# A change to a kernel

A Trainium2 kernel in Tile for eight cores. Each change is traced through the code before it is run; then its result is given, and at the end why.

## The inputs

From the reference program:

~~~python
kernel_name = 'mk_flamingo_gated_d2_seqx_r4_d7c4d1'
~~~

The reference program's inputs, by name, type and shape, before any split over the cores:

~~~text
x: bfloat16 [4, 1024, 256]
ctx_768: bfloat16 [4, 77, 192]
g_xattn: bfloat16 [2]
g_ffn: bfloat16 [2]
L0_xattn_Wq: bfloat16 [256, 256]
L0_xattn_bq: bfloat16 [256]
L0_xattn_Wk: bfloat16 [192, 256]
L0_xattn_bk: bfloat16 [256]
L0_xattn_Wv: bfloat16 [192, 256]
L0_xattn_bv: bfloat16 [256]
L0_ffn_gate_w: bfloat16 [8, 256]
L0_ffn_w1: bfloat16 [8, 512, 256]
L0_ffn_w2: bfloat16 [8, 256, 512]
L0_ffn_w3: bfloat16 [8, 512, 256]
L1_xattn_Wq: bfloat16 [256, 1024]
L1_xattn_Wk: bfloat16 [192, 1024]
L1_xattn_Wv: bfloat16 [192, 1024]
L1_xattn_Wo: bfloat16 [1024, 256]
L1_xattn_bo: bfloat16 [256]
L1_ffn_gate_w: bfloat16 [8, 256]
L1_ffn_w_gate: bfloat16 [8, 1024, 256]
L1_ffn_w_up: bfloat16 [8, 1024, 256]
L1_ffn_w_down: bfloat16 [8, 256, 1024]
~~~

## The kernel

This version passes the check below. Parts that the changes do not touch are left out, as marked.

~~~python
import contextlib
from concourse import bass, mybir
from concourse.kernels.custom_comms.operand import DstId, remote_transfer
from concourse.libnrt import PhysicalAddress, get_dma_mask_from_physical, logical_to_physical_core_id
BF = mybir.dt.bfloat16
F32 = mybir.dt.float32
ALU = mybir.AluOpType
ACTF = mybir.ActivationFunctionType
AX = mybir.AxisListType
GROUP = [list(range(8))]
P = 128
NT = 4
D = 256
LK = 77
HEADS = 16
LEVELS = 5
T = 32
JT = 10
ND = 7
NB = 8 + ND
JL = HEADS * LK - 9 * 128
EPS = 1e-5
def input_shard_spec():
    b = ("core_a", "core_b")
    return {
        "x": (b, "hbm", None),
        "ctx_768": (b, None, None),
        "L1_ffn_w_gate": ("hbm", None, None),
        "L1_ffn_w_up": ("hbm", None, None),
        "L1_ffn_w_down": ("hbm", None, None),
    }
def _route(arm, rank):
    lg = arm.logical
    src = logical_to_physical_core_id(lg, arm.node_id_4, trn_type="TRN2")
    dst = logical_to_physical_core_id(lg - lg % 8 + rank, arm.node_id_4, trn_type="TRN2")
    pa = PhysicalAddress.from_phys(dst)
    mask = get_dma_mask_from_physical(src, dst)
    return DstId(rid=pa.rid, pnc=pa.pnc), [e for e in range(16) if mask >> e & 1]
def _mask(engines):
    return sum(1 << e for e in engines)
def kernel(tc, ins, outs):
    nc = tc.nc
    V, A, G, PE = nc.vector, nc.scalar, nc.gpsimd, nc.tensor
    def full(k):
        t = ins[k]
        return t[tuple(slice(None) for _ in t.shape)]
# ... lines 47 to 54 left out
    ):
        def psA():
            return pa_pool.tile([P, 2, 512], F32, name="psa")
        def psB(dtype=F32):
            return pb_pool.tile([P, 512 if dtype == F32 else 1024], dtype, name="psb", tag="psb")
        bqk = cp.tile([1, 2, D], BF, name="bqk")
        ident = cp.tile([P, P], BF, name="ident")
        identf = cp.tile([P, P], F32, name="identf")
# ... lines 63 to 69 left out
        xb = ap.tile([P, NT, D], BF, name="xb")
        nc.sync.dma_start(out=xb[:], in_=full("x").flatten_outer_dims().rearrange("(n p) d -> p n d", p=P))
        ctx = ap.tile([LK, 192], BF, name="ctx")
        A.dma_start(out=ctx[:], in_=full("ctx_768").flatten_outer_dims())
        def load_c(k, n, eng):
            t = wp.tile([P, 2, n], BF, name=k, tag="wl" if n == 1024 else k, bufs=4 if n == 1024 else 1)
            eng.dma_start(out=t[:96, :, :], in_=ins[k][:, :].rearrange("(c p) h -> p c h", p=96))
            return t
        wk0 = load_c("L0_xattn_Wk", 256, A)
        wq0T = wp.tile([P, 2, D], BF, name="wq0T")
        nc.sync.dma_start_transpose(out=wq0T[:], in_=full("L0_xattn_Wq"))
        xT = ap.tile([P, 2, 512], BF, name="xT")
        nc.sync.dma_start_transpose(out=xT[:], in_=full("x").flatten_outer_dims())
        wv0 = load_c("L0_xattn_Wv", 256, A)
        bv = cp.tile([1, D], BF, name="bv")
        G.dma_start(out=bv[:], in_=full("L0_xattn_bv").unsqueeze(0))
        gin = cp.tile([P, 4], BF, name="gin")
        G.dma_start(out=gin[:, 0:2], in_=full("g_xattn").partition_broadcast(P))
        G.dma_start(out=gin[:, 2:4], in_=full("g_ffn").partition_broadcast(P))
        gws = cp.tile([8, 2, D], BF, name="gws")
        G.dma_start(out=gws[:, 0, :], in_=full("L0_ffn_gate_w"))
        G.dma_start(out=gws[:, 1, :], in_=full("L1_ffn_gate_w"))
        bo = cp.tile([1, D], BF, name="bo")
        G.dma_start(out=bo[:], in_=full("L1_xattn_bo").unsqueeze(0))
        def wbuf(shape, name):
            return bp.tile(shape, BF, name=name, tag="wbuf")
        wk1 = load_c("L1_xattn_Wk", 1024, nc.sync)
        wv1 = load_c("L1_xattn_Wv", 1024, nc.sync)
        wq1T = wp.tile([P, 8, D], BF, name="wq1T", tag="wl", bufs=4)
        nc.sync.dma_start_transpose(out=wq1T[:], in_=full("L1_xattn_Wq"))
        wo1 = wp.tile([P, 8, D], BF, name="wo1", tag="wl", bufs=4)
# ... lines 101 to 104 left out
        ys_d = nc.dram_tensor("ys_scratch", [NB * P, D], BF)
        ysv = ys_d[:, :].rearrange("(b p) d -> p b d", p=P)
# ... lines 107 to 109 left out
        ones = cp.tile([P, P], BF, name="ones")
        V.memset(ones[:], 1.0)
        tri = cp.tile([P, P], BF, name="tri")
        G.affine_select(out=tri[:], in_=ones[:], compare_op=ALU.is_gt, fill=0.0,
                        base=0, pattern=[[1, P]], channel_multiplier=-1)
        iota256 = cp.tile([P, D], F32, name="iota256")
        G.iota(iota256[:], pattern=[[1, D]], base=0, channel_multiplier=0, allow_small_or_imprecise_dtypes=True)
        iob = cp.tile([P, D], BF, name="iob")
        V.tensor_copy(out=iob[:], in_=iota256[:])
        jcol = cp.tile([P, 1], F32, name="jcol")
        pcol = cp.tile([P, 1], F32, name="pcol")
        G.iota(pcol[:], pattern=[[0, 1]], base=0, channel_multiplier=1, allow_small_or_imprecise_dtypes=True)
        sel4 = cp.tile([P, 4], F32, name="sel4")
# ... lines 123 to 125 left out
        blk = cp.tile([P, P], BF, name="blk")
        G.memset(blk[:], 0.0)
        jg = cp.tile([P, 1], F32, name="jg")
# ... lines 129 to 132 left out
        V.tensor_tensor(out=jcol[:], in0=pcol[:], in1=jg[:], op=ALU.subtract)
        onef = cp.tile([P, P], F32, name="onef")
        V.memset(onef[:], 1.0)
        tg = cp.tile([P, 4], F32, name="tg")
        A.activation(out=tg[:], in_=gin[:], func=ACTF.Exp, scale=2.0)
        V.tensor_scalar(out=tg[:], in0=tg[:], scalar1=1.0, scalar2=None, op0=ALU.add)
        V.reciprocal(out=tg[:], in_=tg[:])
        V.tensor_scalar(out=tg[:], in0=tg[:], scalar1=-2.0, scalar2=1.0, op0=ALU.mult, op1=ALU.add)
        pari = cp.tile([P, 2], F32, name="pari")
# ... lines 142 to 144 left out
        qm = cp.tile([P, 2, P], BF, name="qm")
        for k in range(2):
            V.tensor_scalar(out=qm[:, k, :], in0=ones[:], scalar1=pari[:, k:k + 1], scalar2=None, op0=ALU.mult)
        selT = cp.tile([P, HEADS * LK], BF, name="selT")
        hsel = cp.tile([P, JT, HEADS], BF, name="hsel")
# ... lines 150 to 155 left out
        triI = cp.tile([8, 8], BF, name="triI")
        tri8 = cp.tile([8, 8], BF, name="tri8")
        V.tensor_scalar(out=tri8[:], in0=tri[:8, :8], scalar1=128.0, scalar2=None, op0=ALU.mult)
        V.tensor_tensor(out=triI[:], in0=tri[:8, :8], in1=ident[:8, :8], op=ALU.add)
        thr3 = cp.tile([8, 3], F32, name="thr3")
        V.tensor_scalar(out=thr3[:], in0=iota256[:8, 1:4], scalar1=128.0, scalar2=None, op0=ALU.mult)
        dbase = cp.tile([P, 8 + ND], F32, name="dbase")
        V.tensor_scalar(out=dbase[:, 8:8 + ND], in0=iota256[:, 0:ND], scalar1=-128.0, scalar2=-1023.0, op0=ALU.mult, op1=ALU.add)
        V.tensor_scalar(out=dbase[:, 0:8], in0=iota256[:, 0:8], scalar1=-128.0, scalar2=896.0, op0=ALU.mult, op1=ALU.add)
        iob1 = cp.tile([P, P], BF, name="iob1")
        V.tensor_scalar(out=iob1[:], in0=iota256[:, 0:P], scalar1=1.0, scalar2=None, op0=ALU.add)
        ones1 = cp.tile([P, 1], F32, name="ones1")
        V.memset(ones1[:], 1.0)
        mhalf = cp.tile([P, 1], F32, name="mhalf")
        V.memset(mhalf[:], -0.5)
        epsc = cp.tile([P, 1], F32, name="epsc")
        V.memset(epsc[:], EPS)
        def ln_stats(src, tiles, after=None, out=None):
            n = len(tiles)
            st = kp.tile([P, n, 6], F32, name=f"bnst{n}")
            mv = kp.tile([P, n, 2], F32, name=f"bnmv{n}", bufs=4)
            rs = out if out is not None else kp.tile([P, n], F32, name=f"rstd{n}", bufs=4)[:]
            for k, i in enumerate(tiles):
                V.bn_stats(out=st[:, k, :], in_=src[:, i, :])
                V.bn_aggr(out=mv[:, k, :], in_=st[:, k, :])
            with tc.issue_after(after.ins) if after is not None else contextlib.nullcontext():
                A.activation(out=rs, in_=mv[:, :, 1], func=ACTF.Ln, bias=epsc[:])
            A.activation(out=rs, in_=rs, func=ACTF.Exp, scale=-0.5)
            return mv, rs
        def ln_apply(src, i, mv, rs, k, out):
            V.tensor_scalar(out=out, in0=src[:, i, :], scalar1=mv[:, k, 0:1], scalar2=rs[:, k:k + 1],
                            op0=ALU.subtract, op1=ALU.mult)
        dum = cp.tile([P, 1], F32, name="dum")
        A.preload_act_table_set("natural_log_exp_and_others")
        ctxT = ap.tile([P, 2, LK], BF, name="ctxT")
# ... lines 191 to 194 left out
        CK = ((0, 96), (1, 96))
        wmean = kp.tile([P, 2], F32, name="wmean")
        wc = ap.tile([P, 2, D], F32, name="wc")
        wcc = [ap.tile([P, 2, D], BF, name=f"wcc{k}") for k in range(2)]
        wj = kp.tile([P, D], BF, name="wj", bufs=1)
# ... lines 200 to 202 left out
        V.tensor_scalar(out=wmean[:], in0=wmean[:], scalar1=-1.0 / D, scalar2=None, op0=ALU.mult)
# ... lines 204 to 213 left out
        khl = ap.tile([P, 2, 2, LK], BF, name="khl")
        pkv = pk[:, 0:256].rearrange("p (t k) -> p t k", t=2)[:, :, 0:LK]
        V.tensor_copy(out=khl[:, 0], in_=pkv)
        V.tensor_tensor(out=khl[:, 1], in0=pkv, in1=khl[:, 0], op=ALU.subtract)
        pbq = psB()
        for ht in range(2):
            PE.matmul(pbq[:, ht * 128:(ht + 1) * 128], lhsT=bqk[0:1, 0, ht * 128:(ht + 1) * 128], rhs=ones[0:1, :],
                      start=True, stop=True)
        bqr = ap.tile([P, 2, P], BF, name="bqr")
        A.copy(out=bqr[:].rearrange("p t k -> p (t k)"), in_=pbq[:, 0:256])
        pb = psB()
        n = 0
# ... lines 226 to 229 left out
        bbc = ap.tile([P, LK], F32, name="bbc")
        V.tensor_copy(out=bbc[:], in_=pb[:, 0:LK])
        pA = psB()
        for dt in range(2):
            n = 0
            for ht in range(2):
                for w, hl in ((0, 0), (1, 0), (0, 1)):
                    pa_i = PE.matmul(pA[:, dt * 128:dt * 128 + LK], lhsT=wcc[w][:, ht, dt * 128:(dt + 1) * 128],
                              rhs=khl[:, hl, ht, :], start=n == 0, stop=n == 5)
                    n += 1
        Ac = ap.tile([P, 2, LK], F32, name="Ac")
        pAv = pA[:, 0:256].rearrange("p (t k) -> p t k", t=2)[:, :, 0:LK]
        A.copy(out=Ac[:], in_=pAv)
        Ahl = ap.tile([P, 2, 2, LK], BF, name="Ahl")
        V.tensor_copy(out=Ahl[:, 0], in_=pAv)
        ahl_i = V.tensor_tensor(out=Ahl[:, 1], in0=Ac[:], in1=Ahl[:, 0], op=ALU.subtract)
        pv = psB()
        for c, n in CK:
            with tc.issue_after(pa_i.ins):
                PE.matmul(pv[:LK, 0:D], lhsT=ctxT[:n, c, :], rhs=wv0[:n, c, :], start=c == 0, stop=False)
        PE.matmul(pv[:LK, 0:D], lhsT=ones[0:1, 0:LK], rhs=bv[0:1, :], start=False, stop=True)
        vf = ap.tile([LK, D], F32, name="vf")
        A.copy(out=vf[:], in_=pv[:LK, 0:D])
        mv0, rstd0 = ln_stats(xb, range(NT), ctx_i)
        pS = psB()
        lg = ap.tile([P, NT, LK], F32, name="lg")
        nmx = kp.tile([P, NT], F32, name="nmx")
        ex = ap.tile([P, NT, LK], F32, name="ex")
        sm = kp.tile([P, NT], F32, name="sm")
        rs = kp.tile([P, NT], F32, name="rs")
        eT = ap.tile([LK, 512], F32, name="eT")
        acc = ap.tile([P, NT, D], F32, name="acc")
        for i in range(NT):
            n = 0
            for dt in range(2):
                for hl in range(2):
                    PE.matmul(pS[:, i * 128:i * 128 + LK], lhsT=xT[:, dt, i * 128:(i + 1) * 128],
                              rhs=Ahl[:, hl, dt, :], start=n == 0, stop=n == 3)
                    n += 1
            V.scalar_tensor_tensor(out=lg[:, i, :], in0=pS[:, i * 128:i * 128 + LK], scalar=rstd0[:, i:i + 1],
                                   in1=bbc[:], op0=ALU.mult, op1=ALU.add)
            V.tensor_reduce(out=nmx[:, i:i + 1], in_=lg[:, i, :], axis=AX.X, op=ALU.max, negate=True)
            A.activation(out=ex[:, i, :], in_=lg[:, i, :], func=ACTF.Exp, bias=nmx[:, i:i + 1], accum_out=sm[:, i:i + 1])
        gwT = cp.tile([P, 2, 2, 8], F32, name="gwT")
        gwb = cp.tile([P, 2, 2, 8], BF, name="gwb")
        pt = psB(BF)
        for l in range(2):
            for dt in range(2):
                PE.transpose(out=pt[:, (l * 2 + dt) * 8:(l * 2 + dt + 1) * 8], in_=gws[:, l, dt * 128:(dt + 1) * 128],
                             identity=ident[:8, :8])
        V.tensor_copy(out=gwb[:].rearrange("p l t e -> p (l t e)"), in_=pt[:, 0:32])
        pm = psB()
# ... lines 282 to 284 left out
        for l in range(2):
            V.scalar_tensor_tensor(out=gwT[:, l], in0=pm[:, l * 8:(l + 1) * 8].unsqueeze(1).to_broadcast([P, 2, 8]),
                                   scalar=-1.0 / D, in1=gwb[:, l], op0=ALU.mult, op1=ALU.add)
        def gate_raw(pg, i, l, p=None):
            p = psB() if p is None else p
            for dt in range(2):
                PE.transpose(out=p[:, dt * 128:(dt + 1) * 128], in_=acc[:, i, dt * 128:(dt + 1) * 128], identity=identf[:])
            aT = kp.tile([P, 2, 128], F32, name="accT", bufs=3)
            A.copy(out=aT[:].rearrange("p t k -> p (t k)"), in_=p[:, 0:256])
            for dt in range(2):
                PE.matmul(pg[:, i * 8:(i + 1) * 8], lhsT=aT[:, dt, :], rhs=gwT[:, l, dt, :], start=dt == 0, stop=dt == 1)
        xnh = ap.tile([P, NT, D], BF, name="xnh", tag="xh", bufs=1)
        r0 = ap.tile([P, NT], F32, name="r0")
        pe_ = psB()
        for i in range(NT):
            ts = slice(i * 128, (i + 1) * 128)
            PE.transpose(out=pe_[:LK, ts], in_=ex[:, i, :], identity=identf[:])
            A.copy(out=eT[:, ts], in_=pe_[:LK, ts])
            V.reciprocal(out=rs[:, i:i + 1], in_=sm[:, i:i + 1])
            V.tensor_tensor(out=rs[:, i:i + 1], in0=rs[:, i:i + 1], in1=tg[:, 0:1], op=ALU.mult)
        for i in range(NT):
            if i % 2 == 0:
                po2 = psA()
                pg = psB() if i == 0 else pg
            po = po2[:, i % 2, 0:D]
            PE.matmul(po, lhsT=eT[:, i * 128:(i + 1) * 128], rhs=vf[:], start=True, stop=True)
            V.scalar_tensor_tensor(out=acc[:, i, :], in0=po, scalar=rs[:, i:i + 1], in1=xb[:, i, :],
                                   op0=ALU.mult, op1=ALU.add)
            gate_raw(pg, i, 0, po2[:, i % 2, 256:512])
            mv, _ = ln_stats(acc, (i,), out=r0[:, i:i + 1])
            xnh_i = V.tensor_scalar(out=xnh[:, i, :], in0=acc[:, i, :], scalar1=mv[:, 0, 0:1], scalar2=r0[:, i:i + 1],
                                    op0=ALU.subtract, op1=ALU.mult)
        wt = ap.tile([P, 2, NT], F32, name="wt")
        posu = ap.tile([P, NT, 2], mybir.dt.uint32, name="posu")
        val = ap.tile([P, NT, NB + 1], F32, name="val")
        eid = ap.tile([1, ND], mybir.dt.int32, name="eid")
        A.activation(out=dum[:], in_=r0[:, 3:4], func=ACTF.Silu)
        def route():
            gl = ap.tile([P, NT, 8], F32, name="gl")
            V.tensor_tensor(out=gl[:], in0=pg[:, 0:32].rearrange("p (n e) -> p n e", e=8),
                            in1=r0[:].unsqueeze(2).to_broadcast([P, NT, 8]), op=ALU.mult)
            m8 = ap.tile([P, NT, 8], F32, name="m8")
            i8 = ap.tile([P, NT, 8], mybir.dt.uint32, name="i8")
# ... lines 328 to 330 left out
            i8f = ap.tile([P, NT, 2], F32, name="i8f")
            V.tensor_copy(out=i8f[:], in_=i8[:, :, 0:2])
            oh = ap.tile([P, NT, 2, 8], BF, name="oh")
            V.tensor_tensor(out=oh[:], in0=iob[:, 0:8].unsqueeze(1).unsqueeze(1).to_broadcast([P, NT, 2, 8]),
                            in1=i8f[:].unsqueeze(3).to_broadcast([P, NT, 2, 8]), op=ALU.is_equal)
            m = ap.tile([P, NT, 8], BF, name="m")
            V.tensor_tensor(out=m[:], in0=oh[:, :, 0, :], in1=oh[:, :, 1, :], op=ALU.add)
            mf = m[:].rearrange("p n e -> p (n e)")
            pp = psB()
            PE.matmul(pp[:, 0:32], lhsT=tri[:], rhs=mf, start=True, stop=False)
            for s in range(1, NT):
                PE.matmul(pp[:, s * 8:32], lhsT=ones[:], rhs=mf[:, 0:32 - s * 8], start=False, stop=s == NT - 1)
            ppv = pp[:, 0:32].rearrange("p (n e) -> p n e", e=8)
            V.scalar_tensor_tensor(out=val[:, :, 0:8], in0=ppv, scalar=1.0, in1=m[:], op0=ALU.add, op1=ALU.mult)
            yield
            pc = psB()
            for i in range(NT):
                PE.matmul(pc[:8, 0:1], lhsT=m[:, i, :], rhs=ones[:, 0:1], start=i == 0, stop=i == NT - 1)
            nj = kp.tile([8, 3], F32, name="nj", bufs=1)
            nbf = kp.tile([8, 1], F32, name="nbf", bufs=1)
            V.tensor_scalar(out=nj[:], in0=thr3[:], scalar1=pc[:8, 0:1], scalar2=None, op0=ALU.is_lt, op1=ALU.add,
                            accum_out=nbf[:])
            nbb = ap.tile([8, P], BF, name="nbb")
            V.tensor_scalar(out=nbb[:], in0=ones[:8, :], scalar1=nbf[:], scalar2=None, op0=ALU.mult)
            PE.matmul(pc[:, 32:40], lhsT=nbb[:], rhs=tri8[:], start=True, stop=True)
            dl = kp.tile([P, 8], F32, name="dl", bufs=1)
            V.tensor_tensor(out=dl[:], in0=pc[:, 32:40], in1=dbase[:, 0:8], op=ALU.add)
            sh = kp.tile([P, NT, 8], F32, name="sh", bufs=1)
# ... lines 359 to 361 left out
            ps4 = kp.tile([P, NT, 2, 8], F32, name="ps4", bufs=1)
            V.tensor_tensor(out=ps4[:], in0=sh[:].unsqueeze(2).to_broadcast([P, NT, 2, 8]), in1=oh[:], op=ALU.mult)
            psr = kp.tile([P, NT, 2], F32, name="psr", bufs=1)
            V.tensor_reduce(out=psr[:], in_=ps4[:], axis=AX.X, op=ALU.add)
            posf = kp.tile([P, NT, 2], F32, name="posf", bufs=1)
            V.scalar_tensor_tensor(out=posf[:], in0=i8f[:], scalar=128.0, in1=psr[:], op0=ALU.mult, op1=ALU.add)
            V.tensor_copy(out=posu[:], in_=posf[:])
            u = kp.tile([P, 2 * NT, ND], F32, name="u", bufs=1)
            w = kp.tile([P, 2 * NT, ND], F32, name="w", bufs=1)
# ... lines 371 to 377 left out
            cmp = kp.tile([8, ND], BF, name="cmp", bufs=1)
# ... lines 379 to 381 left out
            d12 = kp.tile([P, NT], F32, name="d12")
# ... lines 383 to 388 left out
        kT1 = ap.tile([P, 8, LK], BF, name="kT1")
        vT1 = ap.tile([P, 8, LK], BF, name="vT1")
        A1 = ap.tile([P, 2, HEADS, LK], BF, name="A1")
        vo_d = nc.dram_tensor("vo_scratch", [HEADS, LK, D], BF)
        vo77p = [kp.tile([LK, 8, D], BF, name=f"vo77{q}", tag="aT", bufs=2) for q in range(2)]
        vo77 = [vo77p[q // 2][:, 4 * (q % 2):4 * (q % 2) + 4, :] for q in range(4)]
        vo = ap.tile([P, JT, D], BF, name="vo")
        G.memset(vo[64:128, 9, :], 0.0)
        vflat = vo_d[:, :, :].rearrange("h k d -> (h k) d")
        def pre_kv(wsrc, dst):
            p = psA()
            for it in range(8):
                for c, n in CK:
                    PE.matmul(p[:, it // 4, (it % 4) * 128:(it % 4) * 128 + LK], lhsT=wsrc[:n, c, it * 128:(it + 1) * 128],
                              rhs=ctxT[:n, c, :], start=c == 0, stop=c == 1)
            A.copy(out=dst[:], in_=p[:].rearrange("p b (t k) -> p (b t) k", t=4)[:, :, 0:LK])
        def pre_a1(dt, q):
            for par in range(2):
                p = psB()
                for t in range(2):
                    hh = q * 4 + t * 2 + par
                    lo = par * 64
                    PE.matmul(p[:, t * 128:t * 128 + LK], lhsT=wq1T[lo:lo + 64, hh // 2, dt * 128:(dt + 1) * 128],
                              rhs=kT1[lo:lo + 64, hh // 2, :], start=True, stop=True)
                A.mul(out=A1[:, dt, :, :].rearrange("p (q t r) k -> p q r t k", q=4, t=2)[:, q, par],
                      in_=p[:, 0:256].rearrange("p (t k) -> p t k", t=2)[:, :, 0:LK], mul=0.125)
        def pre_vo(q, wide=False):
            p = psA() if wide else None
            for par in range(2):
                b = p[:, par, :] if wide else psB()[:]
                for t in range(2):
                    hh = q * 4 + t * 2 + par
                    lo = par * 64
                    PE.matmul(b[:LK, t * D:(t + 1) * D], lhsT=vT1[lo:lo + 64, hh // 2, :], rhs=wo1[lo:lo + 64, hh // 2, :],
                              start=True, stop=True)
                if not wide:
                    A.copy(out=vo77[q].rearrange("k (t r) d -> k r t d", t=2)[:, par],
                           in_=b[:LK, :].rearrange("p (t d) -> p t d", t=2))
            if wide:
                A.copy(out=vo77[q].rearrange("k (t r) d -> k r t d", t=2), in_=p[:LK].rearrange("p r (t d) -> p r t d", t=2))
            nc.sync.dma_start(out=vo_d[q * 4:(q + 1) * 4, :, :].rearrange("h k d -> k h d"), in_=vo77[q])
            if q == 3:
                nc.sync.dma_start(out=vo[:, 0:9, :], in_=vflat[0:1152, :].rearrange("(t p) d -> p t d", p=P))
                nc.sync.dma_start(out=vo[:JL, 9, :], in_=vflat[1152:1232, :])
                nc.sync.dma_start(out=vo[JL:JL + 1, 9, :], in_=bo[:])
        pieces = [lambda t=t, q=q: pre_a1(t, q) for t in range(2) for q in range(4)]
        xn2 = ap.tile([P, NT, D], BF, name="xn2", tag="xh", bufs=1)
        xn2T = ap.tile([P, 2, 512], BF, name="xn2T", tag="x2T", bufs=1)
        def ln2(i, after=None):
            st = kp.tile([P, 6], F32, name="st2")
            mv = kp.tile([P, 2], F32, name="mv2", bufs=4)
            rstd = kp.tile([P, 1], F32, name="rstd2", bufs=4)
            V.bn_stats(out=st[:], in_=acc[:, i, :])
            V.bn_aggr(out=mv[:], in_=st[:])
            with tc.issue_after(after.ins):
                A.activation(out=rstd[:], in_=mv[:, 1:2], func=ACTF.Ln, bias=epsc[:])
            A.activation(out=rstd[:], in_=rstd[:], func=ACTF.Exp, scale=-0.5)
            V.tensor_scalar(out=xn2[:, i, :], in0=acc[:, i, :], scalar1=mv[:, 0:1], scalar2=rstd[:],
                            op0=ALU.subtract, op1=ALU.mult)
        pre_kv(wk1, kT1)
        pre_kv(wv1, vT1)
        steps = route()
        next(steps)
        y_d = nc.dram_tensor("y_scratch", [8 * P, D], BF)
        ydv = y_d[:, :].rearrange("(t p) d -> p t d", p=P)
        zt = cp.tile([P, D], BF, name="zt")
        G.memset(zt[:], 0.0)
        nc.sync.dma_start(out=ydv, in_=zt[:].unsqueeze(1).to_broadcast([P, 8, D]))
        ysb = kp.tile([P, 8, D], BF, name="ysb", tag="t4", bufs=4)
        hb = kp.tile([P, 4, 4, P], BF, name="hb", tag="t4", bufs=4)
        ohb = kp.tile([P, 2, 2, NT, P], BF, name="ohb", tag="t4", bufs=4)
        xsT = ap.tile([P, 2, 2, 2, P], BF, name="xsT", tag="xnT", bufs=1)
        def pick(q):
            n = min(2, NB - 2 * q)
            for i in range(NT):
                for k in range(n):
                    V.tensor_scalar(out=ohb[:, q % 2, k, i, :], in0=iob1[:], scalar1=val[:, i, 2 * q + k:2 * q + k + 1],
                                    scalar2=None, op0=ALU.is_equal)
            p = psB()
            for dt in range(2):
                for i in range(NT):
                    PE.matmul(p[:, dt * D:dt * D + n * 128].rearrange("p (k r) -> p k r", k=n),
                              lhsT=xnh[:, i, dt * 128:(dt + 1) * 128], rhs=ohb[:, q % 2, 0:n, i, :],
                              start=i == 0, stop=i == NT - 1)
            A.copy(out=xsT[:, q % 2, :, 0:n, :].rearrange("p t k r -> p t (k r)"),
                   in_=p[:].rearrange("p (t c) -> p t c", t=2)[:, :, 0:n * 128])
        def pick1(k):
            for i in range(NT):
                V.tensor_scalar(out=ohb[:, 0, k, i, :], in0=iob1[:], scalar1=val[:, i, k:k + 1], scalar2=None, op0=ALU.is_equal)
            p = psB()
            for dt in range(2):
                for i in range(NT):
                    PE.matmul(p[:, dt * 128:(dt + 1) * 128], lhsT=xnh[:, i, dt * 128:(dt + 1) * 128],
                              rhs=ohb[:, 0, k, i, :], start=i == 0, stop=i == NT - 1)
            A.copy(out=xsT[:, 0, :, k, :], in_=p[:, 0:D].rearrange("p (t r) -> p t r", t=2))
        eids = {}
        def ups(b):
            if b >= 8:
                eids[b] = nc.values_load(eid[0:1, b - 8:b - 7], engines=[mybir.EngineType.PE], min_val=0, max_val=7,
                                         skip_runtime_bounds_check_because="a count of 8 comparisons, clamped to 7")
            e = eids.get(b, b)
            pp = psA()
            for k, w in enumerate((w1a, w3a)):
                for f in range(4):
                    c = e * 512 + f * 128
                    for dt in range(2):
                        PE.matmul(pp[:, k, f * 128:(f + 1) * 128],
                                  lhsT=w[:, dt, c:c + 128] if b < 8 else w[:, dt, bass.ds(c, 128)],
                                  rhs=xsT[:, (b // 2) % 2, dt, b % 2, :], start=dt == 0, stop=dt == 1)
            s = kp.tile([P, 512], BF, name="s0")
            silu = A.activation(out=s[:], in_=pp[:, 0, :], func=ACTF.Silu)
            V.tensor_tensor(out=hb[:, b % 4].rearrange("p f k -> p (f k)"), in0=pp[:, 1, :], in1=s[:], op=ALU.mult)
            return silu
        def down(b):
            e = eids.get(b, b)
            po = psB()
            for f in range(4):
                PE.matmul(po[:, 0:D], lhsT=hb[:, b % 4, f, :],
                          rhs=w2a[:, f, e * D:(e + 1) * D] if b < 8 else w2a[:, f, bass.ds(e * D, D)],
                          start=f == 0, stop=f == 3)
            A.copy(out=ysb[:, b % 8, :], in_=po[:, 0:D])
            A.dma_start(out=ysv[:, b], in_=ysb[:, b % 8, :])
        for q in range(4):
            pre_vo(q, True)
        pick1(0)
        pick1(1)
        next(steps)
        for b in range(NB):
            if b % 2 == 0 and b + 2 < NB:
                pick(b // 2 + 1)
            silu = ups(b)
            if b:
                down(b - 1)
            if pieces and b > 1:
                pieces.pop(0)()
        nmT = ap.tile([P, 512], BF, name="nmT")
        rts = [ap.tile([P, 256], BF, name=f"rt{k}") for k in range(2)]
        for t in [nmT] + rts:
            G.memset(t[:], 0.0)
        eTs = [kp.tile([P, JT, 256], BF, name="eT1", tag="aT", bufs=2) for _ in range(2)]
        for t in eTs:
            G.memset(t[64:128, 9, :], 1.0)
        with tc.issue_after(silu.ins):
            pre_l = A.preload_act_table_set("natural_log_exp_and_others")
        down(NB - 1)
        yg = kp.tile([P, NT, 2, D], BF, name="yg", tag="t4", bufs=4)
        for i in range(NT):
            for k in range(2):
                gat_i = G.indirect_dma_start(out=yg[:, i, k], out_offset=None, in_=ys_d[:, :],
                                     in_offset=bass.IndirectOffsetOnAxis(ap=posu[:, i, k:k + 1], axis=0))
        wga = wbuf([P, 4, 2, 1024], "wga")
        wua = wbuf([P, 4, 2, 1024], "wua")
        wda = wbuf([P, 4, 8, D], "wda")
        wgT, wuT, wdT = ([t[:, e] for e in range(4)] for t in (wga, wua, wda))
        for e in range(4):
            tr_i = nc.sync.dma_start_transpose(out=wgT[e], in_=ins["L1_ffn_w_gate"][e])
            if e == 0:
                tc.add_manual_dep(tr_i.ins, gat_i.ins.name,
                                  mybir.DependencyInfo(mybir.DependencyClass.Sync, mybir.DependencyReason.DATA),
                                  reason="the gathers of the expert outputs go first")
            nc.sync.dma_start_transpose(out=wuT[e], in_=ins["L1_ffn_w_up"][e])
            nc.sync.dma_start_transpose(out=wdT[e], in_=ins["L1_ffn_w_down"][e])
        tc.no_sync_barrier()
        for i in range(NT):
            for k in range(2):
                V.scalar_tensor_tensor(out=acc[:, i, :], in0=yg[:, i, k, :], scalar=wt[:, k, i:i + 1], in1=acc[:, i, :],
                                       op0=ALU.mult, op1=ALU.add)
            ln2(i, pre_l)
            if i % 2 == 0:
                p = psB(BF)
            for dt in range(2):
                c = (i % 2) * 256 + dt * 128
                PE.transpose(out=p[:, c:c + 128], in_=xn2[:, i, dt * 128:(dt + 1) * 128], identity=ident[:])
            A.copy(out=xn2T[:, :, i * 128:(i + 1) * 128],
                   in_=p[:, (i % 2) * 256:(i % 2 + 1) * 256].rearrange("p (t k) -> p t k", t=2))
        A1f = A1[:].rearrange("p t h k -> p t (h k)")
        def tw(j):
            return 128 if j < 9 else JL
        def row_max(h):
            p = psB(BF)
            for k in range(2):
                i = 2 * h + k
                nm = kp.tile([P, HEADS], BF, name="nm", bufs=4)
                for g in range(2):
                    pp = psA()
                    for u in range(2):
                        for dt in range(2):
                            c = (2 * g + u) * 4 * LK
                            PE.matmul(pp[:, u, 0:4 * LK], lhsT=xn2T[:, dt, i * 128:(i + 1) * 128],
                                      rhs=A1f[:, dt, c:c + 4 * LK], start=dt == 0, stop=dt == 1)
                    V.tensor_reduce(out=nm[:, 8 * g:8 * g + 8].rearrange("p (u h) -> p u h", u=2),
                                    in_=pp[:, :, 0:4 * LK].rearrange("p u (h k) -> p u h k", h=4),
                                    axis=AX.X, op=ALU.max, negate=True)
                PE.transpose(out=p[:HEADS, k * 128:(k + 1) * 128], in_=nm[:], identity=ident[:])
            V.tensor_copy(out=nmT[:HEADS, h * 256:(h + 1) * 256], in_=p[:HEADS, 0:256])
        def exps(h):
            hs = slice(h * 256, (h + 1) * 256)
            for jj in range(5):
                p = psB()
                for q in range(2):
# ... lines 589 to 592 left out
                    for dt in range(2):
                        PE.matmul(o, lhsT=A1f[:, dt, js], rhs=xn2T[:, dt, hs], start=dt == 0, stop=False)
                    PE.matmul(o, lhsT=selT[:, js], rhs=nmT[:, hs], start=False, stop=True)
                if jj < 4:
                    A.activation(out=eTs[h][:, 2 * jj:2 * jj + 2, :].rearrange("p j t -> p (j t)"), in_=p[:], func=ACTF.Exp)
# ... lines 598 to 601 left out
        def sums(h):
            e_ = eTs[h]
            p = psB()
            for j in range(JT):
                w = tw(j)
                PE.matmul(p[:HEADS, 0:256], lhsT=hsel[:w, j, :], rhs=e_[:w, j, :], start=j == 0, stop=j == JT - 1)
            ls = kp.tile([HEADS, 256], F32, name="ls", bufs=1)
            A.activation(out=ls[:], in_=p[:HEADS, 0:256], func=ACTF.Ln)
            A.activation(out=rts[h][:HEADS, :], in_=ls[:], func=ACTF.Exp, scale=-1.0)
# ... lines 611 to 627 left out
        def values(h):
            e_ = eTs[h]
            for k in range(2):
                i = 2 * h + k
                po = psB()
                o = po[:, 0:D]
                for j in range(JT):
                    PE.matmul(o, lhsT=e_[:, j, k * 128:(k + 1) * 128], rhs=vo[:, j, :], start=j == 0, stop=j == JT - 1)
                V.scalar_tensor_tensor(out=acc[:, i, :], in0=o, scalar=tg[:, 1:2], in1=acc[:, i, :],
                                       op0=ALU.mult, op1=ALU.add)
# ... lines 638 to 647 left out
        xg_d = nc.dram_tensor("xg_scratch", [8 * P, D], BF)
        xgv = xg_d[:, :].rearrange("(t p) d -> p t d", p=P)
        rx = ap.tile([P, 8, 4, 3], BF, name="rx")
        V.tensor_copy(out=rx[:, :, :, 1], in_=pcol[:].unsqueeze(1).to_broadcast([P, 8, 4]))
        for t in range(8):
            V.memset(rx[:, t, :, 2], float(t))
        xn3b = ap.tile([P, NT, D], BF, name="xn3b", tag="xh", bufs=1)
        r3 = ap.tile([P, NT], F32, name="r3")
        pg = psB()
# ... lines 657 to 662 left out
        mx = kp.tile([P, NT], F32, name="mx1")
        V.tensor_reduce(out=mx[:], in_=pgv, axis=AX.X, op=ALU.max)
        ge = ap.tile([P, NT, 8], F32, name="ge")
        V.tensor_tensor(out=ge[:], in0=pgv, in1=mx[:].unsqueeze(2).to_broadcast([P, NT, 8]), op=ALU.subtract)
        V.tensor_tensor(out=ge[:], in0=ge[:], in1=r3[:].unsqueeze(2).to_broadcast([P, NT, 8]), op=ALU.mult)
        A.activation(out=ge[:], in_=ge[:], func=ACTF.Exp)
        sm = kp.tile([P, NT], F32, name="sm1")
        V.tensor_reduce(out=sm[:], in_=ge[:], axis=AX.X, op=ALU.add)
        V.reciprocal(out=sm[:], in_=sm[:])
        aff = ap.tile([P, 2, NT, 4], F32, name="aff")
        V.tensor_tensor(out=aff[:], in0=ge[:].rearrange("p n (g e) -> p g n e", g=2),
                        in1=sm[:].unsqueeze(1).unsqueeze(3).to_broadcast([P, 2, NT, 4]), op=ALU.mult)
        every = [wp.tile([P, 8, 2, D], BF, name=f"every{j}") for j in range(2)]
        for t in every:
            G.memset(t[:].rearrange("p r n d -> p (r n d)").bitcast(F32), 0.0)
        xgp = ap.tile([P, NT, D], BF, name="xgp")
        agp = ap.tile([P, NT, 4], F32, name="agp")
        ysum = ap.tile([P, NT, D], BF, name="ysum")
# ... lines 681 to 689 left out
        a = ap.tile([P, 8, 4], F32, name="a")
        own = kp.tile([P, NT, 4], F32, name="own")
        V.tensor_scalar(out=own[:], in0=aff[:, 0], scalar1=pari[:, 1:2], scalar2=None, op0=ALU.mult)
        V.scalar_tensor_tensor(out=a[:, 0:4, :], in0=aff[:, 1], scalar=pari[:, 0:1], in1=own[:], op0=ALU.mult, op1=ALU.add)
        cc.wait_inc(cc.sems[0], 16, acquire=[agp[:]])
        V.tensor_copy(out=a[:, 4:8, :], in_=agp[:])
        ar = ap.tile([P, 8, P], F32, name="ar", tag="f4", bufs=3)
        prow = psA()
        arep = ap.tile([P, 8, 4, T], F32, name="arep", tag="f4", bufs=3)
# ... lines 699 to 706 left out
        A.activation(out=dum[:], in_=ar[:, 0, 0:1], func=ACTF.Silu)
        arf = ar[:].rearrange("p t k -> p (t k)")
        step = 1.0 / T
        thr = kp.tile([P, 1], F32, name="thr")
        V.tensor_scalar(out=thr[:], in0=jcol[:], scalar1=step, scalar2=None, op0=ALU.mult)
        lo1 = kp.tile([P, 1], F32, name="lo1")
        V.memset(lo1[:], 0.0)
        junk = kp.tile([P, 1024], BF, name="junk", tag="t4", bufs=4)
        for lv in range(LEVELS):
            cnt = kp.tile([P, 1], F32, name="cnt")
            V.tensor_scalar(out=junk[:], in0=arf, scalar1=thr[:], scalar2=None, op0=ALU.is_ge, op1=ALU.add, accum_out=cnt[:])
            gk = kp.tile([P, 1], BF, name="gk")
# ... lines 719 to 721 left out
            base = kp.tile([P, 1], F32, name="base")
            V.tensor_scalar(out=base[:], in0=lo1[:], scalar1=-step, scalar2=None, op0=ALU.add)
            lo2 = kp.tile([P, 1], F32, name="lo2")
            if lv < LEVELS - 1:
                nb = kp.tile([P, 1], F32, name="nb")
                V.scalar_tensor_tensor(out=nb[:], in0=jcol[:], scalar=step / T, in1=base[:], op0=ALU.mult, op1=ALU.add)
                thr = kp.tile([P, 1], F32, name="thr")
# ... lines 729 to 733 left out
        lsel = kp.tile([P, 2, 4], F32, name="lsel")
        V.tensor_scalar(out=lsel[:, 0, :], in0=sel4[:], scalar1=lo1[:], scalar2=None, op0=ALU.mult)
        V.scalar_tensor_tensor(out=lsel[:, 1, :], in0=sel4[:], scalar=step, in1=lsel[:, 0, :], op0=ALU.mult, op1=ALU.add)
        plo = psB()
        PE.matmul(plo[:, 0:8], lhsT=onef[:], rhs=lsel[:].rearrange("p k e -> p (k e)"), start=True, stop=True)
        lohi = kp.tile([P, 2, 4], F32, name="lohi")
        V.tensor_copy(out=lohi[:].rearrange("p k e -> p (k e)"), in_=plo[:, 0:8])
        lo, hi = lohi[:, 0, :], lohi[:, 1, :]
        m2 = ap.tile([P, 8, 2, 4], BF, name="m2")
        V.tensor_tensor(out=m2[:, :, 0, :], in0=a[:], in1=hi.unsqueeze(1).to_broadcast([P, 8, 4]), op=ALU.is_ge)
        ge_lo = kp.tile([P, 8, 4], BF, name="ge_lo")
        V.tensor_tensor(out=ge_lo[:], in0=a[:], in1=lo.unsqueeze(1).to_broadcast([P, 8, 4]), op=ALU.is_ge)
        V.tensor_tensor(out=m2[:, :, 1, :], in0=ge_lo[:], in1=m2[:, :, 0, :], op=ALU.subtract)
# ... lines 747 to 760 left out
        cgt = kp.tile([P, 4], F32, name="cgt")
        V.tensor_copy(out=cgt[:], in_=pn[:, 0:4])
        ppv = pp_[:, 0:64].rearrange("p (t k e) -> p t k e", t=8, k=2)
        pe1 = kp.tile([P, 8, 4], F32, name="pe1")
        V.tensor_tensor(out=pe1[:], in0=ppv[:, :, 1, :], in1=cgt[:].unsqueeze(1).to_broadcast([P, 8, 4]), op=ALU.add)
        V.tensor_tensor(out=pe1[:], in0=pe1[:], in1=m2[:, :, 1, :], op=ALU.mult)
        pg1 = kp.tile([P, 8, 4], F32, name="pg1")
        V.tensor_tensor(out=pg1[:], in0=ppv[:, :, 0, :], in1=m2[:, :, 0, :], op=ALU.mult)
        V.tensor_tensor(out=pe1[:], in0=pe1[:], in1=pg1[:], op=ALU.add)
        un = kp.tile([P, 8, 4], F32, name="un")
        V.tensor_scalar(out=un[:], in0=ge_lo[:], scalar1=-4096.0, scalar2=4096.0, op0=ALU.mult, op1=ALU.add)
        pos = ap.tile([P, 8, 4], F32, name="pos")
        V.tensor_tensor(out=pos[:], in0=pe1[:], in1=un[:], op=ALU.add)
        V.tensor_copy(out=rx[:, :, :, 0], in_=a[:])
# ... lines 775 to 777 left out
        PT = ap.tile([P, 2, 8, P], BF, name="PT")
        xe = ap.tile([P, 2, D], BF, name="xe")
        U32 = mybir.dt.uint32
        Pms, gsls, idxs, xis = {}, {}, {}, {}
        def onehot(e):
            Pm = kp.tile([P, 8, D], BF, name="Pm", tag="t4", bufs=4)
            for t in range(8):
                V.tensor_scalar(out=Pm[:, t, :], in0=iob[:], scalar1=pos[:, t, e:e + 1], scalar2=None, op0=ALU.is_equal)
            Pms[e] = Pm
            xis[e] = kp.tile([P, 2, D], BF, name="xi", bufs=4)
        def slots(e):
            pgs = psB()
            for rh in range(2):
                for t in range(8):
                    PE.matmul(pgs[:, rh * 4:rh * 4 + 3], lhsT=Pms[e][:, t, rh * 128:(rh + 1) * 128], rhs=rx[:, t, e, :],
                              start=t == 0, stop=t == 7)
            gsl = kp.tile([P, 2, 4], F32, name="gsl", bufs=4)
            V.tensor_copy(out=gsl[:, :, 0:3], in_=pgs[:, 0:8].rearrange("p (r c) -> p r c", r=2)[:, :, 0:3])
            idx = kp.tile([P, 2, 8], U32, name="idx", bufs=4)
            V.scalar_tensor_tensor(out=idx[:, :, 0:1], in0=gsl[:, :, 2:3], scalar=128.0, in1=gsl[:, :, 1:2],
                                   op0=ALU.mult, op1=ALU.add)
            gsls[e], idxs[e] = gsl, idx
        def gather(e):
            p = psB(BF)
            for rh in range(2):
                xr = kp.tile([P, D], BF, name="xr", bufs=4)
                G.indirect_dma_start(out=xr[:], out_offset=None, in_=xg_d[:, :],
                                     in_offset=bass.IndirectOffsetOnAxis(ap=idxs[e][:, rh, 0:1], axis=0))
                for dt in range(2):
                    PE.transpose(out=p[:, dt * D + rh * 128:dt * D + (rh + 1) * 128], in_=xr[:, dt * 128:(dt + 1) * 128],
                                 identity=ident[:])
            A.copy(out=xis[e][:].rearrange("p t r -> p (t r)"), in_=p[:, 0:512])
        def expert_up(e):
            xi = xis[e]
            h = wp.tile([P, 8, D], BF, name="h1", tag="wl", bufs=4)
            for ip in range(4):
# ... lines 814 to 820 left out
                s_ = kp.tile([P, 512], BF, name="s1t")
# ... lines 822 to 825 left out
        def expert_down(e, h):
            pd = psB()
            for rh in range(2):
# ... lines 829 to 833 left out
                else:
                    ye = kp.tile([P, D], BF, name="ye", bufs=3)
# ... lines 836 to 863 left out
        yd = ap.tile([P, 8, D], BF, name="yd", tag="f4", bufs=3)
        for g in (1, 0):
            nc.sync.dma_start(out=yd[:, 4 * g:4 * g + 4], in_=ydv[:, 4 * g:4 * g + 4])
        def scatter(t0):
            py = psB()
            for k in range(2):
                o = py[:, k * D:(k + 1) * D]
                PE.matmul(o, lhsT=ident[:], rhs=yd[:, t0 + k, :], start=True, stop=False)
                for rh in range(2):
                    PE.matmul(o, lhsT=PT[:, rh, t0 + k, :], rhs=xe[:, rh, :], start=False, stop=rh == 1)
            return py
        of = outs[0][:, :, :].flatten_outer_dims().rearrange("(r n p) d -> p r n d", p=P, n=NT)
        yt = ap.tile([P, NT, D], BF, name="yt", tag="xnT", bufs=1)
        fin = ap.tile([P, NT, D], BF, name="fin", tag="x2T", bufs=1)
# ... lines 878 to 908 left out
~~~

## The check

Each version is built for the chip and then run in the instruction-level simulator with its race detector on. The run must end, and the outputs must be finite and agree with the reference within bounds. A version can fail by a data race, a semaphore race, a deadlock, NaN or inf, wrong values, a read of memory that it has not written, or a refusal by the build. The simulator fills memory that was never written with NaN and refuses most reads of bytes that still belong to an earlier tile. Tile gives a tile its slot at its first write; tiles of one tag take their slots in the order in which the code first writes them, while other ready work may be reordered; a deadlock over slots is found when the kernel is built.

## Change 1, to the kernel above

~~~diff
--- before.py
+++ after.py
@@ -252,6 +252,7 @@
         A.copy(out=vf[:], in_=pv[:LK, 0:D])
         mv0, rstd0 = ln_stats(xb, range(NT), ctx_i)
         pS = psB()
+        score_is = []
         lg = ap.tile([P, NT, LK], F32, name="lg")
         nmx = kp.tile([P, NT], F32, name="nmx")
         ex = ap.tile([P, NT, LK], F32, name="ex")
@@ -263,9 +264,10 @@
             n = 0
             for dt in range(2):
                 for hl in range(2):
-                    PE.matmul(pS[:, i * 128:i * 128 + LK], lhsT=xT[:, dt, i * 128:(i + 1) * 128],
+                    sc_i = PE.matmul(pS[:, i * 128:i * 128 + LK], lhsT=xT[:, dt, i * 128:(i + 1) * 128],
                               rhs=Ahl[:, hl, dt, :], start=n == 0, stop=n == 3)
                     n += 1
+            score_is.append(sc_i)
             V.scalar_tensor_tensor(out=lg[:, i, :], in0=pS[:, i * 128:i * 128 + LK], scalar=rstd0[:, i:i + 1],
                                    in1=bbc[:], op0=ALU.mult, op1=ALU.add)
             V.tensor_reduce(out=nmx[:, i:i + 1], in_=lg[:, i, :], axis=AX.X, op=ALU.max, negate=True)
@@ -292,7 +294,8 @@
             aT = kp.tile([P, 2, 128], F32, name="accT", bufs=3)
             A.copy(out=aT[:].rearrange("p t k -> p (t k)"), in_=p[:, 0:256])
             for dt in range(2):
-                PE.matmul(pg[:, i * 8:(i + 1) * 8], lhsT=aT[:, dt, :], rhs=gwT[:, l, dt, :], start=dt == 0, stop=dt == 1)
+                g_i = PE.matmul(pg[:, i * 8:(i + 1) * 8], lhsT=aT[:, dt, :], rhs=gwT[:, l, dt, :], start=dt == 0, stop=dt == 1)
+            return g_i
         xnh = ap.tile([P, NT, D], BF, name="xnh", tag="xh", bufs=1)
         r0 = ap.tile([P, NT], F32, name="r0")
         pe_ = psB()
@@ -303,14 +306,14 @@
             V.reciprocal(out=rs[:, i:i + 1], in_=sm[:, i:i + 1])
             V.tensor_tensor(out=rs[:, i:i + 1], in0=rs[:, i:i + 1], in1=tg[:, 0:1], op=ALU.mult)
         for i in range(NT):
-            if i % 2 == 0:
-                po2 = psA()
-                pg = psB() if i == 0 else pg
-            po = po2[:, i % 2, 0:D]
+            if i == 0:
+                po2, gt, pg = psA(), psA(), psB()
+            pc0 = (i // 2) * D
+            po = po2[:, i % 2, pc0:pc0 + D]
             PE.matmul(po, lhsT=eT[:, i * 128:(i + 1) * 128], rhs=vf[:], start=True, stop=True)
             V.scalar_tensor_tensor(out=acc[:, i, :], in0=po, scalar=rs[:, i:i + 1], in1=xb[:, i, :],
                                    op0=ALU.mult, op1=ALU.add)
-            gate_raw(pg, i, 0, po2[:, i % 2, 256:512])
+            gate_i = gate_raw(pg, i, 0, gt[:, i % 2, pc0:pc0 + D])
             mv, _ = ln_stats(acc, (i,), out=r0[:, i:i + 1])
             xnh_i = V.tensor_scalar(out=xnh[:, i, :], in0=acc[:, i, :], scalar1=mv[:, 0, 0:1], scalar2=r0[:, i:i + 1],
                                     op0=ALU.subtract, op1=ALU.mult)
@@ -443,10 +446,16 @@
             with tc.issue_after(after.ins):
                 A.activation(out=rstd[:], in_=mv[:, 1:2], func=ACTF.Ln, bias=epsc[:])
             A.activation(out=rstd[:], in_=rstd[:], func=ACTF.Exp, scale=-0.5)
-            V.tensor_scalar(out=xn2[:, i, :], in0=acc[:, i, :], scalar1=mv[:, 0:1], scalar2=rstd[:],
+            return V.tensor_scalar(out=xn2[:, i, :], in0=acc[:, i, :], scalar1=mv[:, 0:1], scalar2=rstd[:],
                             op0=ALU.subtract, op1=ALU.mult)
-        pre_kv(wk1, kT1)
-        pre_kv(wv1, vT1)
+        warm = wk1[:, 0, 0:512]
+        for n, t in ((7, pa_i), (6, score_is[1]), (6, score_is[3])):
+            with tc.issue_after(t.ins):
+                for _ in range(n):
+                    PE.matmul(gt[:, 1, :], lhsT=ident[:], rhs=warm, start=True, stop=True)
+        with tc.issue_after(gate_i.ins):
+            pre_kv(wk1, kT1)
+            pre_kv(wv1, vT1)
         steps = route()
         next(steps)
         y_d = nc.dram_tensor("y_scratch", [8 * P, D], BF)
@@ -458,11 +467,12 @@
         hb = kp.tile([P, 4, 4, P], BF, name="hb", tag="t4", bufs=4)
         ohb = kp.tile([P, 2, 2, NT, P], BF, name="ohb", tag="t4", bufs=4)
         xsT = ap.tile([P, 2, 2, 2, P], BF, name="xsT", tag="xnT", bufs=1)
+        order = [0, 1, 2, 8, 3, 9, 4, 10, 5, 11, 6, 12, 7, 13, 14]
         def pick(q):
             n = min(2, NB - 2 * q)
             for i in range(NT):
                 for k in range(n):
-                    V.tensor_scalar(out=ohb[:, q % 2, k, i, :], in0=iob1[:], scalar1=val[:, i, 2 * q + k:2 * q + k + 1],
+                    V.tensor_scalar(out=ohb[:, q % 2, k, i, :], in0=iob1[:], scalar1=val[:, i, order[2 * q + k]:order[2 * q + k] + 1],
                                     scalar2=None, op0=ALU.is_equal)
             p = psB()
             for dt in range(2):
@@ -482,7 +492,8 @@
                               rhs=ohb[:, 0, k, i, :], start=i == 0, stop=i == NT - 1)
             A.copy(out=xsT[:, 0, :, k, :], in_=p[:, 0:D].rearrange("p (t r) -> p t r", t=2))
         eids = {}
-        def ups(b):
+        def ups(n):
+            b = order[n]
             if b >= 8:
                 eids[b] = nc.values_load(eid[0:1, b - 8:b - 7], engines=[mybir.EngineType.PE], min_val=0, max_val=7,
                                          skip_runtime_bounds_check_because="a count of 8 comparisons, clamped to 7")
@@ -494,20 +505,21 @@
                     for dt in range(2):
                         PE.matmul(pp[:, k, f * 128:(f + 1) * 128],
                                   lhsT=w[:, dt, c:c + 128] if b < 8 else w[:, dt, bass.ds(c, 128)],
-                                  rhs=xsT[:, (b // 2) % 2, dt, b % 2, :], start=dt == 0, stop=dt == 1)
+                                  rhs=xsT[:, (n // 2) % 2, dt, n % 2, :], start=dt == 0, stop=dt == 1)
             s = kp.tile([P, 512], BF, name="s0")
             silu = A.activation(out=s[:], in_=pp[:, 0, :], func=ACTF.Silu)
-            V.tensor_tensor(out=hb[:, b % 4].rearrange("p f k -> p (f k)"), in0=pp[:, 1, :], in1=s[:], op=ALU.mult)
+            V.tensor_tensor(out=hb[:, n % 4].rearrange("p f k -> p (f k)"), in0=pp[:, 1, :], in1=s[:], op=ALU.mult)
             return silu
-        def down(b):
+        def down(n):
+            b = order[n]
             e = eids.get(b, b)
             po = psB()
             for f in range(4):
-                PE.matmul(po[:, 0:D], lhsT=hb[:, b % 4, f, :],
+                PE.matmul(po[:, 0:D], lhsT=hb[:, n % 4, f, :],
                           rhs=w2a[:, f, e * D:(e + 1) * D] if b < 8 else w2a[:, f, bass.ds(e * D, D)],
                           start=f == 0, stop=f == 3)
-            A.copy(out=ysb[:, b % 8, :], in_=po[:, 0:D])
-            A.dma_start(out=ysv[:, b], in_=ysb[:, b % 8, :])
+            A.copy(out=ysb[:, n % 8, :], in_=po[:, 0:D])
+            A.dma_start(out=ysv[:, b], in_=ysb[:, n % 8, :])
         for q in range(4):
             pre_vo(q, True)
         pick1(0)
@@ -519,8 +531,6 @@
             silu = ups(b)
             if b:
                 down(b - 1)
-            if pieces and b > 1:
-                pieces.pop(0)()
         nmT = ap.tile([P, 512], BF, name="nmT")
         rts = [ap.tile([P, 256], BF, name=f"rt{k}") for k in range(2)]
         for t in [nmT] + rts:
@@ -531,6 +541,8 @@
         with tc.issue_after(silu.ins):
             pre_l = A.preload_act_table_set("natural_log_exp_and_others")
         down(NB - 1)
+        for f in pieces:
+            f()
         yg = kp.tile([P, NT, 2, D], BF, name="yg", tag="t4", bufs=4)
         for i in range(NT):
             for k in range(2):
@@ -541,19 +553,23 @@
         wda = wbuf([P, 4, 8, D], "wda")
         wgT, wuT, wdT = ([t[:, e] for e in range(4)] for t in (wga, wua, wda))
         for e in range(4):
-            tr_i = nc.sync.dma_start_transpose(out=wgT[e], in_=ins["L1_ffn_w_gate"][e])
-            if e == 0:
-                tc.add_manual_dep(tr_i.ins, gat_i.ins.name,
+            for t, k in ((wgT, "L1_ffn_w_gate"), (wuT, "L1_ffn_w_up"), (wdT, "L1_ffn_w_down")):
+                w_i = nc.sync.dma_start_transpose(out=t[e], in_=ins[k][e])
+                tc.add_manual_dep(w_i.ins, gat_i.ins.name,
                                   mybir.DependencyInfo(mybir.DependencyClass.Sync, mybir.DependencyReason.DATA),
                                   reason="the gathers of the expert outputs go first")
-            nc.sync.dma_start_transpose(out=wuT[e], in_=ins["L1_ffn_w_up"][e])
-            nc.sync.dma_start_transpose(out=wdT[e], in_=ins["L1_ffn_w_down"][e])
         tc.no_sync_barrier()
+        last = None
+        fl = psB()
         for i in range(NT):
             for k in range(2):
-                V.scalar_tensor_tensor(out=acc[:, i, :], in0=yg[:, i, k, :], scalar=wt[:, k, i:i + 1], in1=acc[:, i, :],
-                                       op0=ALU.mult, op1=ALU.add)
-            ln2(i, pre_l)
+                with tc.issue_after(last.ins) if last is not None and k == 0 else contextlib.nullcontext():
+                    last = V.scalar_tensor_tensor(out=acc[:, i, :], in0=yg[:, i, k, :], scalar=wt[:, k, i:i + 1],
+                                                  in1=acc[:, i, :], op0=ALU.mult, op1=ALU.add)
+                for _ in range(4):
+                    PE.matmul(fl[:, 0:D], lhsT=ident[:], rhs=yg[:, i, k, :], start=True, stop=True)
+            xn_i = ln2(i, pre_l)
+            last = xn_i if i == 1 else last
             if i % 2 == 0:
                 p = psB(BF)
             for dt in range(2):
~~~

### Trace

1. The diff, in order.
 - Scores: `score_is` collects the last score matmul of each `i`. No buffer changes.
 - `gate_raw` returns its last gate matmul.
 - Attention loop: one `po2` and a new `gt`, both `psA()` tiles (`[P, 2, 512]` F32, two banks each). Columns are `pc0 = (i // 2) * D`.
 - `ln2` returns its apply instruction.
 - Warm matmuls: 7 + 6 + 6 writes to `gt[:, 1, :]`, with `lhsT=ident`, `rhs=wk1[:, 0, 0:512]`. `pre_kv` goes under `issue_after(gate_i.ins)`.
 - `order` permutes the 15 blocks in `pick`, `ups`, `down`. Ring indices become `n`, while `val`, `eid`, `ysv` keep `b`.
 - `pieces` now run after the last `down`.
 - All twelve weight transposes get a dependency on `gat_i`.
 - Combine loop: `issue_after(last.ins)`, and 32 matmuls into a new psB tile `fl`.

2. Attention loop. i=0: `po2` bank 0, columns 0:256, and `gt` bank 0, 0:256. i=1: bank 1, 0:256. i=2: bank 0, 256:512. i=3: bank 1, 256:512. Does `start=True` at i=2 harm the data of i=0 in the same bank? The Trainium skill's PSUM page says that it clears written bits over the bank, not data. Each `po` is one complete matmul and the transposes do not accumulate, so no open group loses bits. Gate sums in `pg` accumulate over dt=0,1 back to back in another tile. Reads by Vector and Scalar of one column range against PE writes to the other share a bank, but Tile serializes two engines in one bank of a tensor. The values stand.

3. Slots of psA. Could `po2` and `gt` held together block each other? Both are live at once, so at least two psA slots are needed. The pool line is left out, but the old code already rotated `po2` for i=0 and i=2. The next psA tile is the one of `pre_kv(wk1, kT1)`, first written after both in code order. It can take `po2`'s slot once `acc` of i=3 is formed; the second `pre_kv` can take `gt`'s slot once the warm matmuls are done. None of these needs a later psA tile. The count of slots cannot be formed from printed lines; no cycle appears with two.

4. Warm matmuls, ordering. The first group follows `pa_i`, the others `score_is[1]` and `score_is[3]`; all targets precede them in code. They write `gt[:, 1, :]`, which overlaps the transposes of i=1 and i=3, and `A.copy` reads those. Could a warm write land before the copy? The copies come earlier in the traced code, so Tile tracks a write after read and holds the warm matmul. Useful gate data survives. The NoSync edges point back to matmuls that come earlier in the code and do not depend on the warm matmuls, so they add no cycle.

5. Warm matmuls, operands. Output: 512 F32 columns, one bank. `ident` is `[P, P]` BF and the moving operand 128 × 512 BF, legal sizes. Who writes the moving operand's bytes? The new line is `warm = wk1[:, 0, 0:512]`: partitions 0 to 127, chunk 0, columns 0 to 511. `wk1 = load_c("L1_xattn_Wk", 1024, nc.sync)` allocates `wp.tile([P, 2, n], ...)`, and its only write is `eng.dma_start(out=t[:96, :, :], ...)`. That covers partitions 0 to 95. Partitions 96 to 127 get nothing from it: 32 partitions × 512 elements × 2 bytes are read by the first warm matmul without a writer.

6. Does another line fill those 32 partitions? The existing consumers, `pre_kv`, use `wsrc[:n, c, ...]` with `CK = ((0, 96), (1, 96))`, so nothing there needed them. Tag "wl" has `bufs=4` and first holds `wk1`, `wv1`, `wq1T`, `wo1`, in that order. `wk1` is therefore the first tile of that tag in its slot, and no earlier "wl" tile left bytes there; `h1` comes much later. Lines 101 to 104 sit after the `wo1` tile where its load and the expert weights `w1a`, `w3a`, `w2a` have to be made; a memset of `wk1` there cannot be excluded but nothing printed shows one, and the diff adds none. On the printed lines the tail is unwritten.

7. Does the identity mask the tail? `ident` has nonzero entries on its diagonal in rows 96 to 127, and zeros elsewhere; zero times NaN is NaN as well. With K=128 every output column sums over the NaN rows, so all of `gt[:, 1, :]` becomes NaN. Those results are never read again, and the next owner of the bank starts its groups with `start=True`. So the outputs need not show NaN; the fault is the read itself, which the check counts on its own.

8. Block order. `pick1(0)` and `pick1(1)` match `order[0:2] = 0, 1`. b=0 calls `pick(1)`: columns 2 and 8 into `xsT[:, 1]`. `ups(2)` reads `xsT[:, 1, dt, 0]` as b=2; `ups(3)` reads slot 1 as b=8, with `eid[0:1, 0:1]`. Middle: n=7 is block 10, `xsT` half 1, slot 1, filled by `pick(3)`, whose columns are `order[6:8] = 4, 10`. Last: `pick(7)` has n=1 and uses `order[14] = 14`. Does `down` find its register? `down(n)` runs after `ups(n)`, which stored `eids[b]`. Are `val` columns 8 and up ready at b=0? The only two `next(steps)` calls precede the loop and the old loop had none inside, so no later step of `route` feeds them; the fill itself is in partly left-out lines and is tracked by Tile. `hb` uses n % 4 and `ysb` n % 8 on both sides, and `ysv[:, b]` covers all 15 blocks once. This matches.

9. `pieces`. Previously eight were popped at b=2 to 9; now the same eight run after `down(14)`. They read `kT1` and `wq1T`, both written earlier, and `A1f` is used only in later functions. Their psB tiles are each evacuated by `A.mul`. No removed wait is lost.

10. Transposes. All twelve come from `nc.sync`, one stream, and each now waits with Sync on the last gather. The gather's source and indices do not depend on those weights, so no cycle forms.

11. Combine loop. `fl` is written by PE reading `yg[:, i, k, :]`, fully gathered over 128 partitions. It is never read; its lifetime ends with the i=3 matmuls, and tiles `p` for i=0 and i=2 can take other psB slots. `last` at i=1 is the k=1 combine of i=0; at i=2 it is `xn_i` of i=1; at i=3 the k=1 combine of i=2. All are earlier Vector instructions, so the edges only go backwards. This does not add a hang.

12. Weighing. The block reorder, the moved pieces and the new PSUM columns hold together. The read of `wk1[96:128, 0, 0:512]` in the first warm matmul has no writer on any schedule and is met before the outputs. The forecast is a stop on a read of unwritten memory; the NaN it forms in `gt` is the same fault seen one step later. The remaining doubt is an unprinted fill of that tail, or a simulator that lets unused NaN pass.

Verdict before the run: it reads memory that it has not written, or goes out of bounds (chance of passing: 13 in 100).

### Result

The version read memory that it had not written, or went out of bounds.

~~~text
concourse.bass_interp.WorkerFailure: Worker process crashed during simulation: 1 (exit code 1), 2 (exit code 1), 3 (exit code 1), 4 (exit code 1), 5 (exit code 1), 6 (exit code 1), 7 (exit code 1), 8 (exit code 1)
Worker 1 raised RuntimeError: Attempt to read data for sbuf tensor L1_xattn_Wk_150 (id: 19) accessed memory that's partially uninitialized
(The other workers' errors are in this exception's `raised`, and on stderr.)
~~~

## Trying a fix

Step 5 found this fault: tensor `L1_xattn_Wk_150` is `wk1`, and the uninitialized part is partitions 96 to 127 of `wk1[:, 0, 0:512]`. The repair limits both warm operands to the 96 loaded partitions, keeping all 19 matmuls; other readers of `wk1` already stop there.

~~~diff
--- before.py
+++ after.py
@@ -449,9 +449,9 @@
             return V.tensor_scalar(out=xn2[:, i, :], in0=acc[:, i, :], scalar1=mv[:, 0:1], scalar2=rstd[:],
                             op0=ALU.subtract, op1=ALU.mult)
-        warm = wk1[:, 0, 0:512]
+        warm = wk1[:96, 0, 0:512]
         for n, t in ((7, pa_i), (6, score_is[1]), (6, score_is[3])):
             with tc.issue_after(t.ins):
                 for _ in range(n):
-                    PE.matmul(gt[:, 1, :], lhsT=ident[:], rhs=warm, start=True, stop=True)
+                    PE.matmul(gt[:, 1, :], lhsT=ident[:96, :], rhs=warm, start=True, stop=True)
         with tc.issue_after(gate_i.ins):
             pre_kv(wk1, kT1)
~~~

Both operands now contract over 96 written partitions, and `ident[:96, :]` still gives 128 output partitions by 512 columns, one bank. No tile, slot or edge is added. What the first stop may have hidden is the extra matmuls into `fl` and the block order in `ups` and `down`; steps 8 and 11 found no fault there. The left-out lines leave some doubt, but a pass is likely. Chance of passing: 88 in 100.

The patched version passed the check.

The run confirms that the narrowed operands remove the refused read, and that nothing behind it fails the check; the patched version was not run on a chip. The patch cures the fault and adds no order. All 19 warm matmuls stay, each now over 96 rows instead of 128. The two changed lines were tested only together. A memset of rows 96 to 127 of `wk1` is another place to mend, which was not tried.

## Why change 1 failed

The deciding rule is from the SBUF page of the Trainium skill: an operand's partitions come from dim 0 of its access pattern, so `wk1[:, ...]` takes in every row of the tile, loaded or not. Before the change, `pre_kv` read the tile through `wsrc[:n, c, ...]` and left the tail untouched.

Only the simulator's check objects; on a chip, stale bytes would reach only `gt`, nothing reads the warm results, and the next printed psA user, `pre_kv`, begins each group with `start=c == 0`, which overwrites, as the PSUM page states. A chip run of the failing version: not run.

The trace in hindsight. Step 5 decided it, by setting the new operand against the rows that the load writes. Step 6 left open a fill of the tail in left-out lines, and step 12 a simulator that lets unused NaN pass; the message settles both. Step 7's NaN in `gt` was never reached, and its account of `ident` rests on left-out lines. Step 3 could not count the psA slots, and step 11's "can take other psB slots" assumes a pool size that is not printed; the patched version keeps both arrangements and passes.

To carry over. When a change gives an existing tile a new reader, compare the new operand's partitions and columns with those that the tile's load or any other earlier write has filled. A dummy matmul whose result is never read still has its whole operand checked.
